# A change to a kernel

A Trainium2 kernel in raw Bass. Each change is traced through the code before it is run; then its result is given, and at the end why.

## The inputs

From the reference program:

~~~python
kernel_name = 'mk_hybrid_d1_jaxref_r8_55ced4'
~~~

The reference program's inputs, by name, type and shape:

~~~text
L0_attn_a_x: float32 [8, 256, 256]
L0_attn_a_nu_log: float32 [32]
L0_attn_a_theta_log: float32 [32]
L0_attn_a_B_re: float32 [32, 256]
L0_attn_a_B_im: float32 [32, 256]
L0_attn_a_C_re: float32 [256, 32]
L0_attn_a_C_im: float32 [256, 32]
L0_attn_a_D: float32 [256]
L0_attn_b_Wq: float32 [256, 256]
L0_attn_b_bq: float32 [256]
L0_attn_b_Wk: float32 [256, 256]
L0_attn_b_bk: float32 [256]
L0_attn_b_Wv: float32 [256, 256]
L0_attn_b_bv: float32 [256]
L0_attn_b_Wo: float32 [256, 256]
L0_attn_b_bo: float32 [256]
L0_ffn_W_up: float32 [1024, 256]
L0_ffn_W_gate: float32 [1024, 256]
L0_ffn_W_down: float32 [256, 1024]
~~~

## The kernel

This version passes the check below. Parts that the changes do not touch are left out, as marked.

~~~python
import concourse.bass as bass
from concourse import mybir
from contextlib import ExitStack
def hybrid_block_kernel(nc, x, nu, theta, b_maps, c_maps, dvec,
                        wq, bq, wk, bk, wv, bv, wo, bo, w_up, w_gate, w_down, out):
    F32, F16, BF16, I32 = mybir.dt.float32, mybir.dt.float16, mybir.dt.bfloat16, mybir.dt.int32
    ALU, ACT, AX = mybir.AluOpType, mybir.ActivationFunctionType, mybir.AxisListType
    P = 128
    B, T, D = x.shape
    TT = T // P
    KD = D // P
    FE = w_up.shape[1]
    NE = FE // P
    H = 16
    HD = D // H
    HT = P // HD
    NST = c_maps.shape[0] // 4
    HG = 4
    NG = H // HG
    SLOT = HG * T + HG * P
    CR = 6 * HD
    LN_EPS, Q_EPS = 1e-5, 1e-8
    UP = 2.0 ** 11
    KHID = 0.25 / (UP * UP)
    NEG = -1.0e30
    ROUND = 12582912.0
    ROUND16 = 192.0
    TWO_PI = 6.283185
    BF16_ONES = 1.0 + 0x3F80 * 2.0 ** -23
    Q_PART = (0, 1, 2, 0, 0, 1)
    K_PART = (0, 1, 0, 1, 2, 0)
    NORM_SCALE = (1.0, UP, 1.0, UP)
    ctx = ExitStack()
    with ctx:
        def sb(name, shape, dt):
            return ctx.enter_context(nc.sbuf_tensor(name, shape, dt))
        def sem(name):
            return ctx.enter_context(nc.semaphore(name))
# ... lines 39 to 55 left out
        sgn = sb("sgn", [P, 1], F32)
        col = sb("col", [P, 16], F32)
        steps_i = sb("steps_i", [P, T], I32)
        steps = sb("steps", [P, T], F32)
        rot_out = sb("rot_out", [P, 2, T], F32)
        decay = sb("decay", [P, T], F32)
        ident = sb("ident", [P, P], F32)
        ident_b = sb("ident_b", [P, P], BF16)
        causal = sb("causal", [P, P], BF16)
        ones = sb("ones", [P, P], F32)
        expo = sb("expo", [P, 2], F32)
        wsum = sb("wsum", [P, 4], F32)
        wscale = sb("wscale", [P, 4], F32)
        whalf = sb("whalf", [P, 4], F32)
        k_tanh = sb("k_tanh", [P, 1], F32)
        k_down = sb("k_down", [P, 2], F32)
        w_f = [sb(f"w_f{m}", [P, KD * FE], F32) for m in range(3)]
        absw0 = sb("absw", [P, KD * FE], F32)
        sign0 = sb("sign", [P, KD * FE], F16)
# ... lines 75 to 78 left out
        x1 = sb("x1", [P, TT, D], F32)
        x2 = sb("x2", [P, TT, D], F32)
        x2b = sb("x2b", [P, TT, D], F32)
        x3 = sb("x3", [P, TT, D], F32)
# ... lines 83 to 103 left out
        k_even = sb("k_even", [P, H, T], BF16)
# ... lines 105 to 108 left out
        nmax_t = sb("nmax_t", [3 * H, T], BF16)
        pexp = sb("pexp", [P, 2, SLOT], F32)
# ... lines 111 to 119 left out
        q_st, k_st = ([even, w_f[m][:, :].bitcast(BF16).rearrange("p (h t) -> p h t", h=H)]
                      for m, even in enumerate((q_even, k_even)))
        ffn_ps = [ctx.enter_context(nc.psum_tensor(f"ffn_ps{n}", [P, 2, T], F32)) for n in range(3)]
        att_ps = ctx.enter_context(nc.psum_tensor("att_ps", [P, 3, 512], F32))
        att_side = ctx.enter_context(nc.psum_tensor("att_side", [P, 512], F32))
        ffn_side = ctx.enter_context(nc.psum_tensor("ffn_side", [P, 512], F32))
# ... lines 126 to 134 left out
        s_quant = [sem(f"ffn_weight{m}_quantised") for m in range(3)]
# ... lines 136 to 171 left out
        s_hlo = [sem(f"hidden{f}_low_ready") for f in range(2)]
        s_dn = [sem(f"down{f}_done") for f in range(2)]
        s_res = [sem(f"ffn{f}_residual_ready") for f in range(2)]
        s_qk = sem("q_and_k_done")
# ... lines 176 to 178 left out
        s_p0, s_r1, s_p1, s_p2 = sem("part0_ready"), sem("rest1_ready"), sem("part1_ready"), sem("part2_ready")
        s_st = sem("stacks_in")
        s_s = sem("scores_done")
        s_max = sem("max_done")
        s_mp = sem("max_part_steps")
        s_mt = sem("max_transposed")
        s_ms = sem("max_rows_ready")
        s_mr = sem("max_rows_in")
        s_odd = sem("odd_ones_in")
        s_lt = sem("logits_t_done")
        s_exp = sem("exp_done")
        s_msk = sem("masked")
        s_pv = sem("pv_done")
        s_uc = sem("heads_copied")
        s_ut = sem("heads_turned")
        s_rs = sem("row_sums_inverted")
        s_on = sem("heads_normalised")
        s_oT = sem("attention_ready")
        s_xbo = sem("bias_added")
        s_wo = sem("wo_done")
        s_x3 = sem("x3_ready")
        s_out = sem("out_written")
        def head(g, slot):
            return g // 2 * (H // 2) + 2 * slot + g % 2
        N2 = 2 * NG
        ST = 16 * (len(Q_PART) + len(K_PART))
        maps = [
            (bu_w[:, :, :, :], b_maps.rearrange("(k p) m n -> p k m n", p=P)),
            (c_w[:, :], c_maps),
            (d_b[:, :], dvec.partition_broadcast(P)),
        ]
        att_weights = [
            (bq_c[:, :], bq), (bk_c[:, :], bk),
            (bv_b[:, :], bv.partition_broadcast(P)), (bo_b[:, :], bo.partition_broadcast(P)),
            (wq_s[:, :, :], wq.rearrange("(k p) o -> p k o", p=P)),
# ... lines 214 to 216 left out
        ]
        def settled(eng):
            eng.nop(nofuse=True)
        block = ctx.enter_context(nc.Block())
        @block.sync
        def _(sp):
            x_v = x.rearrange("b (t p) d -> b p t d", p=P)
            o_v = out.rearrange("b (t p) d -> b p t d", p=P)
            sp.dma_start(nu_c[:, :], nu).then_inc(s_nu, 16)
            sp.dma_start(th_c[:, :], theta).then_inc(s_nu, 16)
            sp.dma_start(xin[:, :, :], x_v[0]).then_inc(s_x, 16)
            for dst, src in maps:
                sp.dma_start(dst, src).then_inc(s_maps, 16)
            for m, w in enumerate((w_up, w_gate, w_down)):
                sp.dma_start(w_f[m][:, :].rearrange("p (k e) -> p k e", e=w.shape[1]),
                             w.rearrange("(k p) e -> p k e", p=P)).then_inc(s_wf[m], 16)
            for dst, src in att_weights:
                sp.dma_start(dst, src).then_inc(s_w, 16)
            def load_x(q):
                sp.wait_ge(s_xd, q * TT)
                sp.wait_ge(s_h[0], q)
                sp.dma_start(xin[:, :, :], x_v[q]).then_inc(s_x, 16)
            def stack(odd, m, a):
                part = (Q_PART, K_PART)[m]
                for c in range(len(part)):
                    if part[c] == a:
                        rows = (q_st, k_st)[m][odd][c * HD:(c + 1) * HD].rearrange("i (g k) t -> i g (k t)", g=HT)
                        src = parts[:, a, m * KD:(m + 1) * KD, :].rearrange("p k t -> p (k t)")
                        sp.dma_start(rows, src).then_inc(s_st, 16)
            def first_stacks():
                sp.wait_ge(s_down_q, 2)
                for m in range(2):
                    for a in range(3):
                        sp.wait_ge(s_first, m * 4 + (1, 3, 4)[a])
                        stack(0, m, a)
            def stacks(q, odd):
                for a, ready in enumerate((s_p0, s_p1, s_p2)):
                    sp.wait_ge(ready, q)
                    for m in range(2):
                        stack(odd, m, a)
            def max_rows(q, odd):
                sp.wait_ge(s_ms, q + 1)
                for a in range(3):
                    sp.dma_start(q_st[odd][CR + a:CR + a + 1], nmax_t[a * H:(a + 1) * H]).then_inc(s_mr, 16)
            def store(q):
                sp.wait_ge(s_res[1], q + 1)
                sp.dma_start(o_v[q], x4[:, :, :]).then_inc(s_out, 16)
            def first_trip():
                load_x(2)
                sp.wait_ge(s_ones, 1)
                sp.wait_ge(s_quant[1], NE // 2)
                sp.dma_start(k_st[1][CR:CR + 3], k_even[CR:CR + 3]).then_inc(s_odd, 16)
                first_stacks()
            def second_trip():
                load_x(3)
                max_rows(0, 0)
                stacks(1, 1)
            def trip(b, odd, load=True):
                if load:
                    load_x(b + 3)
                max_rows(b, odd)
                sp.wait_ge(s_lt, b * N2)
                settled(sp)
                stacks(b + 1, 1 - odd)
                store(b - 1)
                sp.wait_ge(s_out, b * 16)
                settled(sp)
            def last_trip(b, odd):
                max_rows(b, odd)
                store(b - 1)
                sp.wait_ge(s_out, b * 16)
            load_x(1)
            first_trip()
# ... lines 290 to 296 left out
            store(B - 1)
            sp.wait_ge(s_out, B * 16)
        @block.gpsimd
        def _(pool):
            g = nc.gpsimd
            n = [0]
            def link(ins):
                n[0] += 1
                ins.then_inc(s_pprep, 1)
                pool.wait_ge(s_pprep, n[0])
            g.iota(steps_i[:, :], pattern=[[1, T]], base=0, channel_multiplier=0)
            g.memset(expo[:, 0:1], -0.5)
# ... lines 309 to 313 left out
            def norm_rstd(n_, q):
                pool.wait_ge(s_mv[n_], q + 1)
                settled(pool)
                g.tensor_scalar(vs[:, n_], mv[:, n_, :, 1], LN_EPS, NORM_SCALE[n_] ** -2,
                                ALU.add, ALU.mult).then_inc(s_vs[n_], 1)
                pool.wait_ge(s_vs[n_], q + 1)
                g.tensor_tensor(rstd[:, n_], vs[:, n_], expo[:, 0:1].to_broadcast([P, TT]),
                                ALU.pow).then_inc(s_rstd[n_], 1)
            def skip(q, apart=False):
                pool.wait_ge(s_h[0], q + 1)
                for t in range(TT):
                    g.tensor_tensor(xd[:, t], h[0][:, t], d_b[:, :], ALU.mult).then_inc(s_dh, 1)
                if apart:
                    pool.wait_ge(s_rec, q * 2 + 2)
                for t in range(TT):
                    pool.wait_ge(s_dh, q * TT + t + 1)
                    g.tensor_tensor(xd[:, t], xd[:, t], xin[:, t], ALU.add).then_inc(s_xd, 1)
            def hidden_low(f, q, u):
                pool.wait_ge(s_hhi[f], q * (NE // 2) + u + 1)
                g.tensor_tensor(hid_lo[:, 2 * u:2 * u + 2], hid[:, u % 2], hid_hi[:, 2 * u:2 * u + 2],
                                ALU.subtract).then_inc(s_hlo[f], 1)
            def quantise_down(u):
                pool.wait_ge(s_half, 1)
                pool.wait_ge(s_sgn[2], u + 1)
                at = slice(2 * u, 2 * u + 2)
                mag, sgn_w = (t.rearrange("p (k e) -> p k e", e=D)[:, at] for t in (absw[2], signs[2]))
                g.tensor_scalar(mag, mag, whalf[:, 2:3], None, ALU.is_gt).then_inc(s_over, 1)
                pool.wait_ge(s_over, u - 1)
                g.tensor_tensor(wd_q[:, at], mag, sgn_w, ALU.mult).then_inc(s_down_q, 1)
            def add_bias(q, first):
                pool.wait_ge(s_res[0], q + 1)
                if not first:
                    pool.wait_ge(s_x3, q)
                for t in range(TT):
                    ins = g.tensor_tensor(x2b[:, t], x2[:, t], bo_b[:, :], ALU.add)
                ins.then_inc(s_xbo, 1)
            def mask(q, k):
                v = pexp[:, k % 2]
                for m, blocks in enumerate((v[:, 0:HG * T].rearrange("p (h q) -> p h q", h=HG)[:, :, 0:P],
                                            v[:, HG * T:SLOT].rearrange("p (h q) -> p h q", h=HG))):
                    pool.wait_ge(s_exp, q * N2 + 2 * k + m + 1)
                    settled(pool)
                    g.affine_select(out=blocks, in_=blocks, compare_op=ALU.is_ge, fill=0.0, base=0,
                                    pattern=[[0, HG], [1, P]], channel_multiplier=-1).then_inc(s_msk, 1)
            g.memset(ones[:, :], 1.0)
            g.memset(ident_b[:, :], 0.0)
            link(g.memset(causal[:, :], 0.0))
            g.affine_select(out=ident_b[:, :], in_=ident_b[:, :], compare_op=ALU.not_equal, fill=1.0, base=0,
                            pattern=[[-1, P]], channel_multiplier=1)
            g.affine_select(out=causal[:, :], in_=causal[:, :], compare_op=ALU.is_ge, fill=NEG, base=0,
                            pattern=[[-1, P]], channel_multiplier=1).then_inc(s_const, 1)
            g.memset(v_s[:, :, :, :], 1.0).then_inc(s_const, 1)
            pool.wait_ge(s_omg, 1)
            g.tensor_tensor(col[:, 5:6], col[:, 4:5], expo[:, 1:2], ALU.pow).then_inc(s_gam, 1)
            norm_rstd(0, 0)
            pool.wait_ge(s_maps, 16 * len(maps))
            skip(0, apart=True)
            norm_rstd(1, 0)
            def first_trip():
                norm_rstd(0, 1)
                for u in (2, 3):
                    quantise_down(u)
                    hidden_low(0, 0, u - 2)
                hidden_low(0, 0, 2)
                hidden_low(0, 0, 3)
                skip(1)
                norm_rstd(2, 0)
                norm_rstd(1, 1)
                norm_rstd(0, 2)
                hidden_low(0, 1, 0)
            def second_trip():
                add_bias(0, first=True)
                for u in range(1, NE // 2):
                    hidden_low(0, 1, u)
                skip(2)
                norm_rstd(2, 1)
                norm_rstd(1, 2)
                mask(0, 0)
                mask(0, 1)
                norm_rstd(0, 3)
                mask(0, 2)
                mask(0, 3)
                skip(3)
                hidden_low(0, 2, 0)
            def trip(b, rec=True, load=True):
                norm_rstd(3, b - 1)
                hidden_low(0, b + 1, 1)
                add_bias(b, first=False)
                hidden_low(0, b + 1, 2)
                hidden_low(0, b + 1, 3)
                norm_rstd(2, b + 1)
# ... lines 405 to 442 left out
        def _(act):
            a = nc.scalar
            def copy_hT(n, q):
                act.wait_ge(s_tr[n], q + 1)
                dst = hT[n] if n in hT else hT_hi[n]
                a.copy(dst[:, :, :], side[n][:, :].rearrange("p (k t) -> p k t", k=KD)).then_inc(s_hi[n], 1)
            def tanh(f, q, u):
                act.wait_ge(s_ug[f], q * NE + 2 * u + 1)
                if u >= 2:
                    act.wait_ge(s_up1[f], q * (NE // 2) + u - 1)
                a.activation(th[:, u % 2], ffn_ps[2 * u % 3][:, :], ACT.Tanh,
                             scale=k_tanh[:, 0:1]).then_inc(s_th[f], 1)
            def high(f, q, u):
                act.wait_ge(s_hid[f], q * (NE // 2) + u + 1)
                a.copy(hid_hi[:, 2 * u:2 * u + 2], hid[:, u % 2]).then_inc(s_hhi[f], 1)
            def swiglu(f, q, us):
                for u in us:
                    tanh(f, q, u)
                    if u:
                        high(f, q, u - 1)
            def biased(q, m):
                act.wait_ge(s_qk, q * 2 + m + 1)
                for t in range(KD):
                    ins = a.activation(qk[:, m * KD + t], att_ps[:, m, t * T:(t + 1) * T], ACT.Identity,
                                       bias=(bq4, bk_c)[m][:, t:t + 1], scale=(HD ** -0.5, 1.0)[m])
                ins.then_inc(s_qkb, 1)
            def max_turned(q):
                act.wait_ge(s_mt, q + 1)
                a.copy(nmax_t[:, :], att_side[0:3 * H, 0:P].bitcast(BF16)).then_inc(s_ms, 1)
            def exp(q, k):
                if k >= 2:
                    act.wait_ge(s_pv, q * NG + k - 1)
                for m, (c0, c1, src) in enumerate((
                        (0, HG * T, att_ps[:, 0:2, :].rearrange("p a b -> p (a b)")),
                        (HG * T, SLOT, att_ps[:, 2, :]))):
                    act.wait_ge(s_lt, q * N2 + 2 * k + m + 1)
                    a.activation(pexp[:, k % 2, c0:c1], src, ACT.Exp).then_inc(s_exp, 1)
            def copy_heads(q):
                act.wait_ge(s_pv, q * NG + 2)
                a.copy(uT[:, :], att_side[:, :]).then_inc(s_uc, 1)
            act.wait_ge(s_nu, 32)
# ... lines 484 to 494 left out
            def magnitudes(m):
                act.wait_ge(s_wf[m], 16)
                a.activation(absw[m], w_f[m][:, :], ACT.Abs, accum_out=wsum[:, m:m + 1]).then_inc(s_abs, 1)
            def sign(m, u):
                c = FE // 2
                a.activation(signs[m][:, u * c:(u + 1) * c], w_f[m][:, u * c:(u + 1) * c],
                             ACT.Sign).then_inc(s_sgn[m], 1)
# ... lines 502 to 511 left out
            def first_trip():
                tanh(0, 0, 0)
                sign(2, 2)
                sign(2, 3)
                tanh(0, 0, 1)
                high(0, 0, 0)
                copy_hT(0, 1)
                tanh(0, 0, 2)
                high(0, 0, 1)
                tanh(0, 0, 3)
                high(0, 0, 2)
                high(0, 0, 3)
                act.wait_ge(s_w, 16 * len(att_weights))
                a.activation(bq4[:, :], bq_c[:, :], ACT.Copy, scale=HD ** -0.5).then_inc(s_bq, 1)
                act.wait_ge(s_bq, 1)
                copy_hT(2, 0)
                biased(0, 0)
                copy_hT(1, 1)
                biased(0, 1)
                tanh(0, 1, 0)
                tanh(0, 1, 1)
                high(0, 1, 0)
            def second_trip():
                copy_hT(0, 2)
                swiglu(0, 1, (2, 3))
                high(0, 1, 3)
                copy_hT(2, 1)
                max_turned(0)
                biased(1, 0)
                copy_hT(1, 2)
                biased(1, 1)
                exp(0, 0)
                exp(0, 1)
                tanh(0, 2, 0)
                exp(0, 2)
                copy_heads(0)
                exp(0, 3)
                tanh(0, 2, 1)
                high(0, 2, 0)
            def trip(b, rec=True):
                if rec:
                    copy_hT(0, b + 2)
                tanh(0, b + 1, 2)
                high(0, b + 1, 1)
                tanh(0, b + 1, 3)
                copy_hT(3, b - 1)
                high(0, b + 1, 2)
                high(0, b + 1, 3)
                act.wait_ge(s_dn[0], b + 2)
                tanh(1, b - 1, 0)
# ... lines 562 to 610 left out
        def _(dve):
            v = nc.vector
            n = [0]
            def link(ins):
                n[0] += 1
                ins.then_inc(s_prep, 1)
                dve.wait_ge(s_prep, n[0])
            def moments(m, q, src):
                for t in range(TT):
                    ins = v.bn_stats(stats[:, m, t], src[:, t])
                ins.then_inc(s_st0[m], 1)
                dve.wait_ge(s_st0[m], q + 1)
                settled(dve)
                for t in range(TT):
                    ins = v.bn_aggr(mv[:, m, t], stats[:, m, t])
                ins.then_inc(s_mv[m], 1)
            def normalise(m, q, src):
                dve.wait_ge(s_rstd[m], q + 1)
                for t in range(TT):
                    ins = v.tensor_scalar(h[m][:, t], src[:, t], mv[:, m, t, 0:1], rstd[:, m, t:t + 1],
                                          ALU.subtract, ALU.mult)
                ins.then_inc(s_h[m], 1)
            def low(m, q):
                dve.wait_ge(s_hi[m], q + 1)
                v.tensor_tensor(hT_lo[m][:, :, :], side[m][:, :].rearrange("p (k t) -> p k t", k=KD),
                                hT_hi[m][:, :, :], ALU.subtract).then_inc(s_lo[m], 1)
            def recurrence(q):
                dve.wait_ge(s_bu, q + 1)
                lo, hi = slice(0, 2 * NST), slice(2 * NST, P)
                v.scalar_tensor_tensor(rec[lo, 0], att_side[lo, 0:T], col[lo, 5:6], cos_t[lo, :], ALU.mult, ALU.mult)
                v.scalar_tensor_tensor(rec[lo, 1], att_side[hi, 0:T], col[lo, 12:13], sin_t[lo, :], ALU.mult,
                                       ALU.mult).then_inc(s_rot, 1)
                dve.wait_ge(s_rot, q * 2 + 1)
                v.tensor_tensor(rec[lo, 2], rec[lo, 0], rec[lo, 1], ALU.add).then_inc(s_rot, 1)
                dve.wait_ge(s_rot, q * 2 + 2)
                v.tensor_tensor_scan(rec[lo, 3], decay[lo, :], rec[lo, 2], 0.0, ALU.mult, ALU.add).then_inc(s_rec, 1)
                dve.wait_ge(s_rec, q * 2 + 1)
                v.tensor_tensor(rec_o[lo, :], rec[lo, 3], rot_out[lo, 0], ALU.mult)
                v.tensor_tensor(rec_o[hi, :], rec[lo, 3], rot_out[lo, 1], ALU.mult).then_inc(s_rec, 1)
            def residual1(q):
                dve.wait_ge(s_xd, q * TT + TT)
                dve.wait_ge(s_y, q + 1)
                v.tensor_tensor(x1[:, :, :].rearrange("p t d -> p (t d)"), att_side[:, :],
                                xd[:, :, :].rearrange("p t d -> p (t d)"), ALU.add).then_inc(s_x1, 1)
                dve.wait_ge(s_x1, q + 1)
            def hidden(f, q, ks):
                for k in ks:
                    u = k // 2
                    if k % 2 == 0:
                        dve.wait_ge(s_th[f], q * (NE // 2) + u + 1)
                        if u >= 2:
                            dve.wait_ge(s_hlo[f], q * (NE // 2) + u - 1)
                        v.scalar_tensor_tensor(up1[:, u % 2], th[:, u % 2], 1.0, ffn_ps[k % 3][:, :],
                                               ALU.add, ALU.mult).then_inc(s_up1[f], 1)
                    else:
                        dve.wait_ge(s_ug[f], q * NE + k + 1)
                        dve.wait_ge(s_up1[f], q * (NE // 2) + u + 1)
                        v.scalar_tensor_tensor(hid[:, u % 2], up1[:, u % 2], KHID, ffn_ps[k % 3][:, :],
                                               ALU.mult, ALU.mult).then_inc(s_hid[f], 1)
            def ffn_residual(f, q, src, dst):
                dve.wait_ge(s_dn[f], q + 1)
                v.scalar_tensor_tensor(dst[:, :, :].rearrange("p t d -> p (t d)"), ffn_side[:, :], k_down[:, 1:2],
                                       src[:, :, :].rearrange("p t d -> p (t d)"),
                                       ALU.mult, ALU.add).then_inc(s_res[f], 1)
            def take_v(q):
                dve.wait_ge(s_v, q + 1)
                for t in range(TT):
                    ins = v.tensor_tensor(v_s[:, t, :, 0:HD],
                                          att_ps[:, 2, t * D:(t + 1) * D].rearrange("p (h d) -> p h d", h=H),
                                          bv_b[:, :].rearrange("p (h d) -> p h d", h=H), ALU.add)
                ins.then_inc(s_vr, 1)
            def first_parts(m):
                ts = slice(m * KD, (m + 1) * KD)
                dve.wait_ge(s_qkb, m + 1)
                v.tensor_copy(parts[:, 0, ts], qk[:, ts, :]).then_inc(s_first, 1)
                dve.wait_ge(s_first, m * 4 + 1)
                v.tensor_tensor(qk_r[:, ts, :], qk[:, ts, :], parts[:, 0, ts], ALU.subtract).then_inc(s_first, 1)
                dve.wait_ge(s_first, m * 4 + 2)
                v.tensor_copy(parts[:, 1, ts], qk_r[:, ts, :]).then_inc(s_first, 1)
                dve.wait_ge(s_first, m * 4 + 3)
                v.tensor_tensor(parts[:, 2, ts], qk_r[:, ts, :], parts[:, 1, ts], ALU.subtract).then_inc(s_first, 1)
            def part0(q):
                dve.wait_ge(s_qkb, q * 2 + 2)
                v.tensor_copy(parts[:, 0], qk[:, :, :]).then_inc(s_p0, 1)
            def part1(q):
                dve.wait_ge(s_r1, q)
                v.tensor_copy(parts[:, 1], qk_r[:, :, :]).then_inc(s_p1, 1)
            def rest1(q):
                dve.wait_ge(s_p0, q)
                v.tensor_tensor(qk_r[:, :, :], qk[:, :, :], parts[:, 0], ALU.subtract).then_inc(s_r1, 1)
            def part2(q):
                dve.wait_ge(s_p1, q)
                v.tensor_tensor(parts[:, 2], qk_r[:, :, :], parts[:, 1], ALU.subtract).then_inc(s_p2, 1)
            def row_max(q, g):
                hs = slice(head(g, 0), head(g, HG - 1) + 1, 2)
                dve.wait_ge(s_s, q * N2 + 2 * g + 1)
                v.tensor_reduce(nmax[:, 1, hs], att_ps[:, 0:2, :].rearrange("p a (h k) -> p (a h) k", k=T), AX.X,
                                ALU.max, negate=True).then_inc(s_max, 1)
                dve.wait_ge(s_s, q * N2 + 2 * g + 2)
                v.tensor_reduce(nmax[:, 0, hs], att_ps[:, 2, :].rearrange("p (h k) -> p h k", k=P), AX.X,
                                ALU.max, negate=True).then_inc(s_max, 1)
            def max_parts(q):
                dve.wait_ge(s_max, q * N2 + N2)
                v.tensor_copy(nmax_p[:, :, 0], nmax[:, :, :]).then_inc(s_mp, 1)
                dve.wait_ge(s_mp, q * 4 + 1)
                v.tensor_tensor(nmax_r[:, :, :], nmax[:, :, :], nmax_p[:, :, 0], ALU.subtract).then_inc(s_mp, 1)
                dve.wait_ge(s_mp, q * 4 + 2)
                v.tensor_copy(nmax_p[:, :, 1], nmax_r[:, :, :]).then_inc(s_mp, 1)
                dve.wait_ge(s_mp, q * 4 + 3)
                v.tensor_tensor(nmax_p[:, :, 2], nmax_r[:, :, :], nmax_p[:, :, 1], ALU.subtract).then_inc(s_mp, 1)
            def normalise_heads(q, half):
                if half == 0:
                    dve.wait_ge(s_uc, q + 1)
                    src = uT
                else:
                    dve.wait_ge(s_pv, q * NG + NG)
                    src = att_side
                v.transpose(heads_t[:, half], src[:, :]).then_inc(s_ut, 1)
                dve.wait_ge(s_ut, q * 2 + half + 1)
                u = heads_t[:, half].rearrange("p (g b e) -> p g b e", g=2, e=2 * HD)
                v.reciprocal(rsum[:, half], u[:, :, :, HD]).then_inc(s_rs, 1)
                dve.wait_ge(s_rs, q * 2 + half + 1)
                v.tensor_tensor(o[:, half].rearrange("p (b g d) -> p g b d", g=2, d=HD), u[:, :, :, 0:HD],
                                rsum[:, half].unsqueeze(3).to_broadcast([P, 2, T // 32, HD]), ALU.mult).then_inc(s_on, 1)
                dve.wait_ge(s_on, q * 2 + half + 1)
                v.transpose(oT[:, half], o[:, half]).then_inc(s_oT, 1)
# ... lines 737 to 782 left out
            def quantise(m, us):
                for u in us:
# ... lines 785 to 792 left out
                    v.scalar_tensor_tensor(out, mag, whalf[:, m:m + 1], sgn_w, ALU.is_gt,
                                           ALU.mult).then_inc(s_quant[m], 1)
            recurrence(0)
            threshold(0)
# ... lines 797 to 811 left out
            def first_trip():
                dve.wait_ge(s_x, 32)
                moments(0, 1, xin)
                hidden(0, 0, (0,))
                quantise(2, (0,))
                hidden(0, 0, (1,))
                normalise(0, 1, xin)
                hidden(0, 0, (2,))
                quantise(2, (1,))
                hidden(0, 0, (3, 4, 5, 6, 7))
                recurrence(1)
                link(v.tensor_scalar(k_down[:, 0:1], wscale[:, 0:1], wscale[:, 1:2], 2.0, ALU.mult, ALU.mult))
                link(v.tensor_scalar(k_down[:, 1:2], k_down[:, 0:1], wscale[:, 2:3], None, ALU.mult))
                ffn_residual(0, 0, x1, x2)
                dve.wait_ge(s_res[0], 1)
                moments(2, 0, x2)
                residual1(1)
                normalise(2, 0, x2)
                moments(1, 1, x1)
                normalise(1, 1, x1)
                first_parts(0)
                low(1, 1)
                first_parts(1)
                hidden(0, 1, (0,))
                take_v(0)
                dve.wait_ge(s_x, 48)
                moments(0, 2, xin)
                normalise(0, 2, xin)
                hidden(0, 1, (1, 2, 3))
            def second_trip():
                hidden(0, 1, (4, 5, 6, 7))
                recurrence(2)
                row_max(0, 0)
                row_max(0, 1)
                row_max(0, 2)
                dve.wait_ge(s_xbo, 1)
                ffn_residual(0, 1, x1, x2)
                dve.wait_ge(s_res[0], 2)
                moments(2, 1, x2)
                row_max(0, 3)
                normalise(2, 1, x2)
                max_parts(0)
                residual1(2)
                moments(1, 2, x1)
                dve.wait_ge(s_x, 64)
                moments(0, 3, xin)
                normalise(1, 2, x1)
                low(1, 2)
                part0(1)
                rest1(1)
                part1(1)
                part2(1)
                hidden(0, 2, (0,))
                normalise(0, 3, xin)
                hidden(0, 2, (1, 2))
                normalise_heads(0, 0)
                normalise_heads(0, 1)
                take_v(1)
                hidden(0, 2, (3,))
                residual3(0, x3)
            def trip(b, rec=True, load=True):
                moments(3, b - 1, x3)
                row_max(b, 0)
                normalise(3, b - 1, x3)
                hidden(0, b + 1, (4,))
                row_max(b, 1)
                hidden(0, b + 1, (5,))
                low(3, b - 1)
                hidden(0, b + 1, (6, 7))
                row_max(b, 2)
                if rec:
                    recurrence(b + 2)
# ... lines 884 to 958 left out
        def _(pe):
            t_ = nc.tensor
            def transpose_norm(m, q):
                pe.wait_ge(s_h[m], q + 1)
                for t in range(TT):
                    for c in range(KD):
                        ins = t_.transpose(side[m][:, c * T + t * P:c * T + (t + 1) * P],
                                           h[m][:, t, c * P:(c + 1) * P], ident[:, :])
                ins.then_inc(s_tr[m], 1)
            def input_maps(q):
                pe.wait_ge(s_hi[0], q + 1)
                for c in range(KD):
                    both = bu_w[:, c].rearrange("p m n -> p (m n)")[:, 2 * NST:6 * NST]
                    ins = t_.matmul(att_side[:, 0:T], both, hT[0][:, c], start=(c == 0), stop=(c == KD - 1))
                ins.then_inc(s_bu, 1)
            def output_map(q):
                pe.wait_ge(s_rec, q * 2 + 2)
                for t in range(TT):
                    ins = t_.matmul(att_side[:, t * D:(t + 1) * D], rec_o[:, t * P:(t + 1) * P], c_w[:, :],
                                    start=True, stop=True)
                ins.then_inc(s_y, 1)
            def up_gate(f, q, ks, fresh=False):
                m = 2 * f + 1
                if ks[0] == 0:
                    pe.wait_ge(s_hi[m], q + 1)
                    pe.wait_ge(s_lo[m], q + 1)
                for k in ks:
                    u, j = k // 2, k % 2
                    if fresh:
                        pe.wait_ge(s_quant[j], u + 1)
                    if k >= 3 and j:
                        pe.wait_ge(s_up1[f], q * (NE // 2) + u)
                    elif k >= 3:
                        pe.wait_ge(s_hid[f], q * (NE // 2) + u - 1)
                    for e in (2 * u, 2 * u + 1):
                        for c in range(KD):
                            for part, src in enumerate((hT_hi[m], hT_lo[m])):
                                ins = t_.matmul(ffn_ps[k % 3][:, e % 2], (wu_q, wg_q)[j][:, c, e * P:(e + 1) * P],
                                                src[:, c], start=(c == 0 and part == 0),
                                                stop=(c == KD - 1 and part == 1))
                    ins.then_inc(s_ug[f], 1)
            def down(f, q, t, fresh=False):
                for e in range(NE):
                    if fresh and e < NE // 2:
                        pe.wait_ge(s_quant[2], e // 2 + 1)
                    elif fresh:
                        pe.wait_ge(s_down_q, e // 2 - 1)
                    if t == 0 and e in (0, NE - 2):
                        pe.wait_ge(s_hlo[f], q * (NE // 2) + NE // 2 - (e == 0))
                    for part, src in enumerate((hid_hi, hid_lo)):
                        ins = t_.matmul(ffn_side[:, t * D:(t + 1) * D], src[:, e, t * P:(t + 1) * P], wd_q[:, e],
                                        start=(e == 0 and part == 0), stop=(e == NE - 1 and part == 1))
                if t == TT - 1:
                    ins.then_inc(s_dn[f], 1)
            def project(q, m):
                pe.wait_ge(s_hi[2], q + 1)
                for t in range(KD):
                    for c in range(KD):
                        ins = t_.matmul(att_ps[:, m, t * T:(t + 1) * T], (wq_s, wk_s)[m][:, c, t * P:(t + 1) * P],
                                        hT[2][:, c], start=(c == 0), stop=(c == KD - 1))
                ins.then_inc(s_qk, 1)
            def project_v(q):
                for t in range(TT):
                    for c in range(KD):
                        ins = t_.matmul(att_ps[:, 2, t * D:(t + 1) * D], hT[2][:, c, t * P:(t + 1) * P],
                                        wv_s[:, c], start=(c == 0), stop=(c == KD - 1))
                ins.then_inc(s_v, 1)
            def scores(q, g, odd):
                if g == 0:
                    pe.wait_ge(s_st, q * ST + ST)
                    pe.wait_ge(s_vr, q + 1)
                else:
                    pe.wait_ge(s_max, q * N2 + 2 * g - 1)
                m2 = causal[:, :].unsqueeze(1).to_broadcast([P, 2, P])
                for j in range(HG // 2):
                    t_.matmul(att_ps[:, j, :].rearrange("p (h k) -> p h k", h=2)[:, :, P:T], ident_b[:, :], m2,
                              start=True, stop=False, skip_group_check=True)
                    for hh in range(2):
                        hd = head(g, 2 * j + hh)
                        ins = t_.matmul(att_ps[:, j, hh * T:(hh + 1) * T], q_st[odd][0:CR, hd, P:T], k_st[odd][0:CR, hd],
                                        start=False, stop=(hh == 1), skip_group_check=True)
                ins.then_inc(s_s, 1)
                if g:
                    pe.wait_ge(s_max, q * N2 + 2 * g)
                m4 = causal[:, :].unsqueeze(1).to_broadcast([P, HG, P])
                t_.matmul(att_ps[:, 2, :].rearrange("p (h k) -> p h k", h=HG), ident_b[:, :], m4,
                          start=True, stop=False, skip_group_check=True)
                for hh in range(HG):
                    hd = head(g, hh)
                    ins = t_.matmul(att_ps[:, 2, hh * P:(hh + 1) * P], q_st[odd][0:CR, hd, 0:P],
                                    k_st[odd][0:CR, hd, 0:P],
                                    start=False, stop=(hh == HG - 1), skip_group_check=True)
                ins.then_inc(s_s, 1)
            def turn_max(q):
                pe.wait_ge(s_mp, q * 4 + 4)
                settled(pe)
                for t in range(TT):
                    ins = t_.transpose(att_side[0:3 * H, t * P // 2:(t + 1) * P // 2].bitcast(BF16),
                                       nmax_p[:, t].rearrange("p a h -> p (a h)"), ident_b[:, :])
                ins.then_inc(s_mt, 1)
            def logits_t(q, g, odd):
                if g == 0:
                    pe.wait_ge(s_mr, q * 48 + 48)
                    pe.wait_ge(s_max, q * N2 + N2)
                else:
                    pe.wait_ge(s_exp, q * N2 + 2 * g - 1)
                for hh in range(HG):
                    hd = head(g, hh)
                    ins = t_.matmul(att_ps[:, hh // 2, (hh % 2) * T:(hh % 2 + 1) * T], k_st[odd][0:CR + 3, hd, 0:P],
                                    q_st[odd][0:CR + 3, hd], start=True, stop=True)
                ins.then_inc(s_lt, 1)
                if g:
                    pe.wait_ge(s_exp, q * N2 + 2 * g)
                for hh in range(HG):
                    hd = head(g, hh)
                    ins = t_.matmul(att_ps[:, 2, hh * P:(hh + 1) * P], k_st[odd][0:CR + 3, hd, P:T],
                                    q_st[odd][0:CR + 3, hd, P:T], start=True, stop=True)
                ins.then_inc(s_lt, 1)
            def weigh_v(q, g):
                pe.wait_ge(s_msk, q * N2 + 2 * g + 1)
                if g == 2:
                    pe.wait_ge(s_uc, q + 1)
                c0 = (g % 2) * T
                for hh in range(HG):
                    t_.matmul(att_side[32 * hh:32 * hh + 32, c0:c0 + T], v_s[:, 0, head(g, hh)],
                              pexp[:, g % 2, hh * T:(hh + 1) * T], start=True, stop=False, skip_group_check=True)
                pe.wait_ge(s_msk, q * N2 + 2 * g + 2)
                for hh in range(HG):
                    ins = t_.matmul(att_side[32 * hh:32 * hh + 32, c0 + P:c0 + T], v_s[:, 1, head(g, hh)],
                                    pexp[:, g % 2, HG * T + hh * P:HG * T + (hh + 1) * P],
                                    start=False, stop=True, skip_group_check=True)
                ins.then_inc(s_pv, 1)
            def project_out(q):
                pe.wait_ge(s_oT, q * 2 + 2)
                for t in range(TT):
                    for c in range(KD):
                        ins = t_.matmul(att_side[:, t * D:(t + 1) * D], oT[:, c, t * P:(t + 1) * P], wo_s[:, c],
                                        start=(c == 0), stop=(c == KD - 1))
                ins.then_inc(s_wo, 1)
# ... lines 1098 to 1103 left out
            transpose_norm(0, 0)
            pe.wait_ge(s_maps, 16 * len(maps))
            input_maps(0)
            stay_busy(8)
            def total(m):
                pe.wait_ge(s_abs, m + 1)
                t_.matmul(att_ps[:, m, 0:1], ones[:, :], wsum[:, m:m + 1], start=True, stop=True).then_inc(s_tot, 1)
            output_map(0)
            total(0)
# ... lines 1113 to 1117 left out
            def first_trip():
                up_gate(0, 0, range(0, 4), fresh=True)
                transpose_norm(0, 1)
                up_gate(0, 0, (4, 5), fresh=True)
                input_maps(1)
                up_gate(0, 0, (6, 7), fresh=True)
                down(0, 0, 0, fresh=True)
                down(0, 0, 1)
                output_map(1)
                stay_busy(11)
                transpose_norm(2, 0)
                stay_busy(3)
                pe.wait_ge(s_w, 16 * len(att_weights))
                pe.wait_ge(s_const, 3)
                project(0, 0)
                transpose_norm(1, 1)
                project(0, 1)
                project_v(0)
                up_gate(0, 1, (0, 1, 2, 3))
            def second_trip():
                transpose_norm(0, 2)
                up_gate(0, 1, (4, 5, 6, 7))
                input_maps(2)
                scores(0, 0, 0)
                down(0, 1, 0)
                scores(0, 1, 0)
                scores(0, 2, 0)
                down(0, 1, 1)
                scores(0, 3, 0)
                output_map(2)
                transpose_norm(2, 1)
                pe.wait_ge(s_x1, 3)
                turn_max(0)
                pe.wait_ge(s_max, N2 - 1)
                project(1, 0)
                transpose_norm(1, 2)
                project(1, 1)
                up_gate(0, 2, (0,))
                pe.wait_ge(s_qkb, 4)
                logits_t(0, 0, 0)
                logits_t(0, 1, 0)
                weigh_v(0, 0)
                logits_t(0, 2, 0)
                weigh_v(0, 1)
                up_gate(0, 2, (1,))
                logits_t(0, 3, 0)
                weigh_v(0, 2)
                up_gate(0, 2, (2,))
                pe.wait_ge(s_exp, N2)
                project_v(1)
                weigh_v(0, 3)
                up_gate(0, 2, (3,))
                project_out(0)
            def trip(b, odd, rec=True):
                pe.wait_ge(s_x3, b)
                if rec:
                    transpose_norm(0, b + 2)
                scores(b, 0, odd)
                up_gate(0, b + 1, (4, 5))
                scores(b, 1, odd)
                up_gate(0, b + 1, (6,))
                transpose_norm(3, b - 1)
                up_gate(0, b + 1, (7,))
                if rec:
                    input_maps(b + 2)
# ... lines 1183 to 1191 left out
                if rec:
                    output_map(b + 2)
                pe.wait_ge(s_max, b * N2 + N2 - 1)
                project(b + 1, 0)
                if rec:
# ... lines 1197 to 1217 left out
                weigh_v(b, 3)
                pe.wait_ge(s_exp, b * N2 + N2)
                project_v(b + 1)
                if rec:
# ... lines 1222 to 1230 left out
            def last_trip(b, odd):
# ... lines 1232 to 1237 left out
                scores(b, 3, odd)
                up_gate(1, b - 1, (2, 3))
                turn_max(b)
                up_gate(1, b - 1, (4, 5, 6, 7))
                logits_t(b, 0, odd)
                logits_t(b, 1, odd)
                for g in range(NG):
                    weigh_v(b, g)
                    if g + 2 < NG:
                        logits_t(b, g + 2, odd)
                project_out(b)
                down(1, b - 1, 0)
                down(1, b - 1, 1)
            first_trip()
            pe.wait_ge(s_ones, 1)
            second_trip()
            pe.wait_ge(s_odd, 16)
            with nc.tensor.Fori(1, B - 4, 2) as b:
                trip(b, 1)
                trip(b + 1, 0)
            trip(B - 3, 1)
            trip(B - 2, 0, rec=False)
            last_trip(B - 1, 1)
            stay_busy(3)
            pe.wait_ge(s_res[1], B - 1)
            transpose_norm(3, B - 1)
            stay_busy(5)
            up_gate(1, B - 1, range(NE))
            down(1, B - 1, 0)
            down(1, B - 1, 1)
def kernel(**inputs):
    import numpy as np
# ... lines 1270 to 1276 left out
    laid = {
        "x": a["a_x"],
        "nu": np.tile(a["a_nu_log"], 4).reshape(128, 1), "theta": np.tile(a["a_theta_log"], 4).reshape(128, 1),
# ... lines 1280 to 1288 left out
    for name, v in laid.items():
        v = np.ascontiguousarray(v)
        arrays[f"in_{name}"] = v
        args.append(nc.dram_tensor(f"in_{name}", v.shape, mybir.dt.from_np(v.dtype), kind="ExternalInput").ap())
    args.append(nc.dram_tensor("out_0", a["a_x"].shape, mybir.dt.float32, kind="ExternalOutput").ap())
# ... lines 1294 to 1297 left out
~~~

## The check

Each version is built for the chip and then run in the instruction-level simulator with its race detector on. The run must end, and the outputs must be finite and agree with the reference within bounds. A version can fail by a data race, a semaphore race, a deadlock, NaN or inf, wrong values, a read of memory that it has not written, or a refusal by the build. The simulator fills memory that was never written with NaN and refuses most reads of bytes that still belong to an earlier tile. The race detector takes semaphore waits and drains, with what follows from them, as order. Queue order serves between TensorE's matmuls and transposes, except in the row-tile case below; on another engine it does not order a compute instruction's write after an earlier compute instruction's read, whatever the distance. It also counts as data races, when nothing orders them, two engines on one PSUM bank and 32-partition quadrant, reads included; two matmuls from different row tiles of one tiling mode into one bank and quadrant; and two Pool instructions in which different Q7 cores both read or both write the same 16 partitions, the cores being counted from each operand's start partition. A wait on an engine's compute instruction covers its earlier compute instructions. Most reads of SBUF or PSUM bytes last written under another tensor's name are refused, padding included.

## Change 1, to the kernel above

~~~diff
--- before.py
+++ after.py
@@ -19,6 +19,11 @@
     NG = H // HG
     SLOT = HG * T + HG * P
     CR = 6 * HD
+    MB, MHIGH, MLOW = 5, 23, 2
+    NM = -(-P // MB)
+    CX, CM = CR + 3, CR + 3 + NM
+    K_POW = [MHIGH - 60 + p * (MHIGH + MLOW) for p in range(MB)]
+    Q_POW = [MHIGH - p for p in K_POW]
     LN_EPS, Q_EPS = 1e-5, 1e-8
     UP = 2.0 ** 11
     KHID = 0.25 / (UP * UP)
@@ -62,6 +67,7 @@
         ident = sb("ident", [P, P], F32)
         ident_b = sb("ident_b", [P, P], BF16)
         causal = sb("causal", [P, P], BF16)
+        later = sb("later", [NM, 2, T], BF16)
         ones = sb("ones", [P, P], F32)
         expo = sb("expo", [P, 2], F32)
         wsum = sb("wsum", [P, 4], F32)
@@ -185,6 +191,8 @@
         s_ms = sem("max_rows_ready")
         s_mr = sem("max_rows_in")
         s_odd = sem("odd_ones_in")
+        s_later = sem("mask_rows_ready")
+        s_rows = sem("mask_rows_in")
         s_lt = sem("logits_t_done")
         s_exp = sem("exp_done")
         s_msk = sem("masked")
@@ -201,7 +209,7 @@
         def head(g, slot):
             return g // 2 * (H // 2) + 2 * slot + g % 2
         N2 = 2 * NG
-        ST = 16 * (len(Q_PART) + len(K_PART))
+        ST = 16 * (len(Q_PART) + len(K_PART) + 1)
         maps = [
             (bu_w[:, :, :, :], b_maps.rearrange("(k p) m n -> p k m n", p=P)),
             (c_w[:, :], c_maps),
@@ -236,6 +244,12 @@
                 sp.wait_ge(s_xd, q * TT)
                 sp.wait_ge(s_h[0], q)
                 sp.dma_start(xin[:, :, :], x_v[q]).then_inc(s_x, 16)
+            def mask_rows(odd, m):
+                sp.dma_start((q_st, k_st)[m][odd][CX:CM],
+                             later[:, m].unsqueeze(1).to_broadcast([NM, H, T])).then_inc(s_rows, 16)
+            def zero_rows(odd):
+                sp.dma_start(q_st[odd][CR:CX].rearrange("a h (u p) -> a (h u) p", p=P),
+                             later[0:CX - CR, 0, 0:P].unsqueeze(1).to_broadcast([CX - CR, H * TT, P])).then_inc(s_st, 16)
             def stack(odd, m, a):
                 part = (Q_PART, K_PART)[m]
                 for c in range(len(part)):
@@ -244,12 +258,16 @@
                         src = parts[:, a, m * KD:(m + 1) * KD, :].rearrange("p k t -> p (k t)")
                         sp.dma_start(rows, src).then_inc(s_st, 16)
             def first_stacks():
+                sp.wait_ge(s_quant[2], 2)
                 sp.wait_ge(s_down_q, 2)
+                mask_rows(0, 0)
+                zero_rows(0)
                 for m in range(2):
                     for a in range(3):
                         sp.wait_ge(s_first, m * 4 + (1, 3, 4)[a])
                         stack(0, m, a)
             def stacks(q, odd):
+                zero_rows(odd)
                 for a, ready in enumerate((s_p0, s_p1, s_p2)):
                     sp.wait_ge(ready, q)
                     for m in range(2):
@@ -266,6 +284,10 @@
                 sp.wait_ge(s_ones, 1)
                 sp.wait_ge(s_quant[1], NE // 2)
                 sp.dma_start(k_st[1][CR:CR + 3], k_even[CR:CR + 3]).then_inc(s_odd, 16)
+                sp.wait_ge(s_later, 1)
+                mask_rows(0, 1)
+                mask_rows(1, 0)
+                mask_rows(1, 1)
                 first_stacks()
             def second_trip():
                 load_x(3)
@@ -355,6 +377,15 @@
                     settled(pool)
                     g.affine_select(out=blocks, in_=blocks, compare_op=ALU.is_ge, fill=0.0, base=0,
                                     pattern=[[0, HG], [1, P]], channel_multiplier=-1).then_inc(s_msk, 1)
+            def later_rows():
+                link(g.memset(later[:, :, :], 0.0))
+                for p in range(MB):
+                    for m, first, power in ((1, p + 1, 2.0 ** K_POW[p]), (0, p, -2.0 ** Q_POW[p])):
+                        ins = g.affine_select(out=later[:, m, P:T], in_=later[:, m, P:T], compare_op=ALU.is_ge,
+                                              fill=power, base=first - 1, pattern=[[-1, P]], channel_multiplier=MB)
+                    link(ins)
+                g.affine_select(out=later[:, 0, P:T], in_=later[:, 0, P:T], compare_op=ALU.is_ge, fill=0.0,
+                                base=MB - 1, pattern=[[-1, P]], channel_multiplier=MB).then_inc(s_later, 1)
             g.memset(ones[:, :], 1.0)
             g.memset(ident_b[:, :], 0.0)
             link(g.memset(causal[:, :], 0.0))
@@ -369,6 +400,7 @@
             pool.wait_ge(s_maps, 16 * len(maps))
             skip(0, apart=True)
             norm_rstd(1, 0)
+            later_rows()
             def first_trip():
                 norm_rstd(0, 1)
                 for u in (2, 3):
@@ -379,12 +411,12 @@
                 skip(1)
                 norm_rstd(2, 0)
                 norm_rstd(1, 1)
+                hidden_low(0, 1, 0)
                 norm_rstd(0, 2)
-                hidden_low(0, 1, 0)
             def second_trip():
-                add_bias(0, first=True)
                 for u in range(1, NE // 2):
                     hidden_low(0, 1, u)
+                add_bias(0, first=True)
                 skip(2)
                 norm_rstd(2, 1)
                 norm_rstd(1, 2)
@@ -532,8 +564,11 @@
                 tanh(0, 1, 1)
                 high(0, 1, 0)
             def second_trip():
+                tanh(0, 1, 2)
                 copy_hT(0, 2)
-                swiglu(0, 1, (2, 3))
+                high(0, 1, 1)
+                tanh(0, 1, 3)
+                high(0, 1, 2)
                 high(0, 1, 3)
                 copy_hT(2, 1)
                 max_turned(0)
@@ -541,8 +576,8 @@
                 copy_hT(1, 2)
                 biased(1, 1)
                 exp(0, 0)
+                tanh(0, 2, 0)
                 exp(0, 1)
-                tanh(0, 2, 0)
                 exp(0, 2)
                 copy_heads(0)
                 exp(0, 3)
@@ -832,26 +867,26 @@
                 first_parts(0)
                 low(1, 1)
                 first_parts(1)
-                hidden(0, 1, (0,))
+                hidden(0, 1, (0, 1))
                 take_v(0)
                 dve.wait_ge(s_x, 48)
                 moments(0, 2, xin)
+                hidden(0, 1, (2, 3))
                 normalise(0, 2, xin)
-                hidden(0, 1, (1, 2, 3))
             def second_trip():
                 hidden(0, 1, (4, 5, 6, 7))
                 recurrence(2)
                 row_max(0, 0)
-                row_max(0, 1)
-                row_max(0, 2)
                 dve.wait_ge(s_xbo, 1)
                 ffn_residual(0, 1, x1, x2)
                 dve.wait_ge(s_res[0], 2)
                 moments(2, 1, x2)
+                row_max(0, 1)
+                normalise(2, 1, x2)
+                row_max(0, 2)
+                residual1(2)
                 row_max(0, 3)
-                normalise(2, 1, x2)
                 max_parts(0)
-                residual1(2)
                 moments(1, 2, x1)
                 dve.wait_ge(s_x, 64)
                 moments(0, 3, xin)
@@ -859,12 +894,13 @@
                 low(1, 2)
                 part0(1)
                 rest1(1)
+                hidden(0, 2, (0,))
                 part1(1)
                 part2(1)
-                hidden(0, 2, (0,))
+                hidden(0, 2, (1,))
                 normalise(0, 3, xin)
-                hidden(0, 2, (1, 2))
                 normalise_heads(0, 0)
+                hidden(0, 2, (2,))
                 normalise_heads(0, 1)
                 take_v(1)
                 hidden(0, 2, (3,))
@@ -1029,14 +1065,10 @@
                     pe.wait_ge(s_vr, q + 1)
                 else:
                     pe.wait_ge(s_max, q * N2 + 2 * g - 1)
-                m2 = causal[:, :].unsqueeze(1).to_broadcast([P, 2, P])
-                for j in range(HG // 2):
-                    t_.matmul(att_ps[:, j, :].rearrange("p (h k) -> p h k", h=2)[:, :, P:T], ident_b[:, :], m2,
-                              start=True, stop=False, skip_group_check=True)
-                    for hh in range(2):
-                        hd = head(g, 2 * j + hh)
-                        ins = t_.matmul(att_ps[:, j, hh * T:(hh + 1) * T], q_st[odd][0:CR, hd, P:T], k_st[odd][0:CR, hd],
-                                        start=False, stop=(hh == 1), skip_group_check=True)
+                for hh in range(HG):
+                    hd = head(g, hh)
+                    ins = t_.matmul(att_ps[:, hh // 2, (hh % 2) * T:(hh % 2 + 1) * T], q_st[odd][0:CM, hd, P:T],
+                                    k_st[odd][0:CM, hd], start=True, stop=True)
                 ins.then_inc(s_s, 1)
                 if g:
                     pe.wait_ge(s_max, q * N2 + 2 * g)
@@ -1135,38 +1167,40 @@
                 project_v(0)
                 up_gate(0, 1, (0, 1, 2, 3))
             def second_trip():
+                up_gate(0, 1, (4, 5))
                 transpose_norm(0, 2)
-                up_gate(0, 1, (4, 5, 6, 7))
+                up_gate(0, 1, (6,))
                 input_maps(2)
+                up_gate(0, 1, (7,))
+                down(0, 1, 0)
                 scores(0, 0, 0)
-                down(0, 1, 0)
+                down(0, 1, 1)
                 scores(0, 1, 0)
+                output_map(2)
                 scores(0, 2, 0)
-                down(0, 1, 1)
+                transpose_norm(2, 1)
                 scores(0, 3, 0)
-                output_map(2)
-                transpose_norm(2, 1)
+                pe.wait_ge(s_max, N2 - 1)
+                project(1, 0)
                 pe.wait_ge(s_x1, 3)
                 turn_max(0)
-                pe.wait_ge(s_max, N2 - 1)
-                project(1, 0)
                 transpose_norm(1, 2)
                 project(1, 1)
                 up_gate(0, 2, (0,))
                 pe.wait_ge(s_qkb, 4)
                 logits_t(0, 0, 0)
+                up_gate(0, 2, (1,))
                 logits_t(0, 1, 0)
                 weigh_v(0, 0)
                 logits_t(0, 2, 0)
+                up_gate(0, 2, (2,))
                 weigh_v(0, 1)
-                up_gate(0, 2, (1,))
                 logits_t(0, 3, 0)
                 weigh_v(0, 2)
-                up_gate(0, 2, (2,))
+                up_gate(0, 2, (3,))
+                weigh_v(0, 3)
                 pe.wait_ge(s_exp, N2)
                 project_v(1)
-                weigh_v(0, 3)
-                up_gate(0, 2, (3,))
                 project_out(0)
             def trip(b, odd, rec=True):
                 pe.wait_ge(s_x3, b)
@@ -1250,6 +1284,7 @@
                 down(1, b - 1, 1)
             first_trip()
             pe.wait_ge(s_ones, 1)
+            pe.wait_ge(s_rows, 64)
             second_trip()
             pe.wait_ge(s_odd, 16)
             with nc.tensor.Fori(1, B - 4, 2) as b:
~~~

### Trace

1. The hunks, in order.
 - Constants: MB=5, MHIGH=23, MLOW=2, NM, CX, CM, K_POW, Q_POW.
 - New SBUF tile `later` [NM,2,T] bf16; new semaphores `s_later` and `s_rows`; `ST` gains one DMA.
 - SP: `mask_rows` and `zero_rows` write rows of `q_st`/`k_st`. `first_stacks` gains a wait on `s_quant[2]`, and `stacks` begins with `zero_rows`.
 - Pool: `later_rows` builds `later`; `hidden_low(0,1,0)` and `add_bias(0)` move.
 - ACT: second trip reordered (tanh, high, exp).
 - DVE: first and second trips reordered (hidden, row_max, residual1, part1).
 - PE: the first half of `scores` drops the causal matmul and contracts 0:CM; the second trip is reordered; a wait `s_rows` 64 is added.

2. Shapes. One bank holds 512 fp32 and `side[n]` is viewed as KD by T, so T=256, D=256, KD=TT=2, H=16, HD=16, CR=96, NE=8. Then NM=ceil(128/5)=26, CX=99, CM=125. A contraction of 125 partitions from partition 0 is legal. `later` costs 1 KiB per partition.

3. Contents of `later`. `affine_select` keeps where the value is at least 0, as the building of `causal` confirms. For m=1 the fill falls where i > 5c+p, later p overriding: i=5c+p+1 ends with 2^K_POW[p], everything beyond 5c+5 with 2^K_POW[4], and i≤5c stays 0. For m=0, i=5c+p ends with -2^Q_POW[p], and the last select clears i>5c+4. Thus each query has exactly one nonzero row.
 K_POW = -37,-12,13,38,63; Q_POW = 60,35,10,-15,-40.
 A later key in the block gives -2^(23+25d) with d≥0, down to -2^123, which is finite. A key beyond the block gives at least 2^23 in size (63-40=23).

4. Is an allowed key disturbed? The diagonal has d=-1, giving -2^(-2) = -0.25. That alters the score by a quarter. The scores feed only `row_max`; `logits_t` contracts `0:CR + 3`, so it omits the mask rows. The maximum is only a common shift inside exp, cancelled by the row sum in `rsum`. The values survive.

5. Rows 96 to 98. `scores` now reads them in q, and k holds ones there. Stale negated maxima would be added unless q is zero. `zero_rows` copies `later[0:3, 0, 0:P]`, which the memset makes zero and no select touches (they act on P:T). Shapes: [3,32,128] on both sides. `ST` is 16*(6+6+1)=208, matching 12 stack DMAs plus one. `scores` waits `q * ST + ST`, so the zeros land first.

6. Reuse of those rows. `max_rows(q)` overwrites them after `s_ms`, which follows max_turned, turn_max, max_parts and all eight `s_max` increments, hence all of `scores(q)`. In `trip`, `zero_rows(1 - odd)` follows `sp.wait_ge(s_lt, b * N2)`, so `logits_t(b-1)`, the last reader in that parity, is done; that PE work had waited on `s_mr`, ordering the old DMA write. In `second_trip` the odd buffer has no earlier maxima.

7. Mask rows. There are four DMAs, (0,1), (1,0), (1,1), (0,0): 64 increments, and PE waits `s_rows` 64 before any `scores`. All come after `s_later`, whose instruction is the last of `later_rows` on Pool; each earlier pair of selects ends in `link`, and the two halves m=0 and m=1 are disjoint bytes. Every operand starts at partition 0, so the Q7 core division is the same. Stacks reach only row 96, so the mask rows persist for both parities.

8. Do the mask DMAs overwrite something still read? The odd buffers are `w_f[0]` and `w_f[1]`, read by ACT's Abs and Sign. SP waits `s_quant[1]` = 4 first; DVE's last such quantise depends on signs. The wait also covers DVE's earlier quantise work. The definition of `q_even` and the exact order of signs are left out. For the even q, SP waits both `s_down_q` 2 (Pool's u=2,3) and `s_quant[2]` 2 (DVE's u=0,1), so every quantised piece of weight 2 is consumed. On the printed lines no reader remains.

9. Early hidden work in the first trip. `hidden(0,1,1)` now writes `hid[:,0]` before `normalise(0,2)`. Is the Pool read by `hidden_low(0,0,2)` finished? DVE has passed `ffn_residual(0,0)`, waiting `s_dn[0]` 1; PE's `down` waited `s_hlo[0]` 4. The order holds without the moved normalise. k=3 writes `hid[:,1]` under the same chain.

10. Cycle check, q=1. PE k=3 waits `s_up1` 5 (DVE k=0); ACT's tanh u=1 needs `s_ug` 11. Pool's `hidden_low(0,1,0)` needs `s_hhi` 5, from DVE k=1, which precedes `normalise(0,2)`; Pool's `norm_rstd(0,2)` then follows.
 Second trip: PE k=4 waits `s_hid` 5, k=5 `s_up1` 6, both issued by DVE before the normalise. ACT tanh u=2 needs `s_ug` 13, given before `transpose_norm(0,2)`. k=6 waits `s_hid` 6; k=7 waits `s_up1` 7, from DVE k=4, which needs `s_hlo` 5. Then DVE k=6 needs `s_hlo` 6, from high(0,1,1), placed before tanh u=3. `down` needs 7 and 8, both reachable before any score. No cycle.

11. DVE and PE through the scores. `row_max(0,0)` follows scores(0,0). `ffn_residual(0,1)` needs `s_xbo` 1, which Pool gives after hidden_low 3, and `s_dn` 2, which PE gives before scores(0,1). scores(0,2) needs `s_max` 3 and 4 from row_max(0,1). `transpose_norm(2,1)` needs normalise(2,1), next on DVE, whose rstd Pool makes after `skip(2)`. residual1(2) needs `s_y` 3, already issued. scores(0,3) needs `s_max` 5, 6 from row_max(0,2). This advances.

12. PSUM after the reorder. `project(1,0)` overwrites att_ps bank 0 after `s_max` 7, row_max(0,3)'s reduce of banks 0 and 1. `turn_max` on att_side still waits `s_x1` 3. `down(0,1,0)` on ffn_side follows `up_gate`, which waited `s_lo[1]` 2, so the last copy and subtract there are over. The `side` list is left out. `transpose_norm(2,1)` and `transpose_norm(1,2)` remain behind `s_h[2]` and, through project, `s_hi[2]`.

13. End of the second trip. PE `up_gate(0,2,(0,))` precedes logits; ACT exp(0,0), tanh, exp(0,1) each have producers earlier on PE. DVE hidden k=0 before part1 needs only tanh, and `logits_t(0,0)` needs `s_mr` 48, which SP issues before `stacks(1,1)`. exp(0,2) waits `s_pv` 1, and weigh_v(0,0) precedes logits_t(0,2). copy_heads needs `s_pv` 2 and releases weigh_v(0,2). k=3 waits `s_up1` 9, from DVE k=0. DVE k=2 waits tanh u=1, after exp(0,3), independent of normalise_heads(0,1). project_v(1) is behind `s_exp` 8. Closed.

14. The new score groups: each matmul has start and stop true. By the Trainium skill's PSUM page, `first_mm` clears the bank's bits but not its data; the earlier head's group in that bank is already complete, so nothing is lost. TensorE order covers the writes.

15. Forecast. No fault follows from the printed lines. The riskiest new access is the score's read of q rows 96 to 98, closed by `zero_rows` counted in `ST` and by the `s_lt` wait before it. The remaining doubt is the unseen storage of `q_even` and `side`. The version is expected to pass.

Verdict before the run: it passes the check (chance of passing: 82 in 100).

### Result

The version passed the check. It also gave the right result on a Trainium2 chip.

## Why change 1 passed

A near version produced NaN or inf:

~~~text
NonfiniteError: att_ps has 19200 nonfinite elements, 14.6484375%
~~~

From that version to this one (the hunks that bear on the fault; 17 others are left out):

~~~diff
--- before.py
+++ after.py
@@ -20,8 +20,8 @@
     SLOT = HG * T + HG * P
     CR = 6 * HD
-    MB, MHIGH, MLOW = 5, 28, 28
+    MB, MHIGH, MLOW = 5, 23, 2
     NM = -(-P // MB)
-    CM = CR + NM
-    K_POW = [MHIGH - 127 + p * (MHIGH + MLOW) for p in range(MB)]
+    CX, CM = CR + 3, CR + 3 + NM
+    K_POW = [MHIGH - 60 + p * (MHIGH + MLOW) for p in range(MB)]
     Q_POW = [MHIGH - p for p in K_POW]
     LN_EPS, Q_EPS = 1e-5, 1e-8
~~~

The riskiest place is the size of the mask products in `scores`: `MB, MHIGH, MLOW = 5, 23, 2` with `K_POW = [MHIGH - 60 + p * (MHIGH + MLOW) ...]`. Each query has one nonzero mask row, so a later key adds one product -2^(23+25d), with d from 0 to 4. The largest magnitude is 2^123, below fp32's overflow at 2^128. The weakest mask is still -2^23.

The near version had 28 and 28, so products of -2^(28+56d). For d=2 that is -2^140, which overflows.

Overflow needs a query i=5c+p with p in 0, 1, 2 and a key j≥i+3. Per head that is 25·372-15·300 = 4800 pairs, and four heads give 19200, the message's count. 19200 at 14.6484375% is 131072 = 128·1024 elements, the size of `att_ps[:, 0:2, :]`; likely the read in `row_max`, which the message does not name.

The smaller exponents leave -2^-2 on the diagonal of queries with p from 1 to 4 (at p=0 the diagonal key's entry is zero), against -2^-28 before. That only shifts `row_max`: `logits_t` contracts `0:CR + 3`, without mask rows, and the shift cancels through `rsum`. `zero_rows` keeps stale maxima out of the scores, now that `scores` reads rows 96 to 98. The deciding rule is fp32 range applied to the code's powers, confirmed by the message's count.

The trace in hindsight. Steps 3 and 4 decided it: the powers, the bound -2^123 and the harmless -0.25 recount correctly. Steps 5 and 6 rightly close the reuse of rows 96 to 98. Step 4 is too broad on one point: a query i=5c meets a zero on its diagonal, so the -0.25 falls only where p is 1 to 4. Step 3 took the finite bound in one clause, without noting how near overflow lies; the near run shows it was the main risk. Steps 8 and 12 rested on left-out lines (`q_even`, the order of the signs, `side`), and step 5 on the ones in k. The pass shows that the check found no race or bad value there.

To carry over. When a causal mask is folded into a matmul as products of powers of two, bound the largest product over every query and key pair below 2^128. Bound also the largest unwanted product on allowed keys, and see whether those scores feed only a cancelled maximum.
